# A change to a kernel

A Trainium2 kernel in raw Bass. Each change is traced through the code before it is run; then its result is given, and at the end why.

## The inputs

From the reference program:

~~~python
kernel_name = 'mk_flamingo_gated_d4_seqx_r8_2cd954'
~~~

The reference program's inputs, by name, type and shape:

~~~text
x: float32 [32, 64, 256]
ctx_2048: float32 [32, 64, 256]
mask_BxS2_bk0: bool [32, 64]
g_xattn: float32 [4]
g_ffn: float32 [4]
L0_ffn_gate_w: float32 [8, 256]
L0_ffn_w1: float32 [8, 256, 176]
L0_ffn_w3: float32 [8, 256, 176]
L0_ffn_w2: float32 [8, 176, 256]
L0_ffn_sw1: float32 [256, 352]
L0_ffn_sw3: float32 [256, 352]
L0_ffn_sw2: float32 [352, 256]
L1_xattn_Wq: float32 [256, 256]
L1_xattn_Wg: float32 [256, 256]
L1_xattn_bg: float32 [256]
L1_xattn_Wkv: float32 [512, 256]
L1_xattn_Wo: float32 [256, 256]
L1_ffn_router_w: float32 [8, 256]
L1_ffn_gate_w: float32 [8, 512, 256]
L1_ffn_up_w: float32 [8, 512, 256]
L1_ffn_down_w: float32 [8, 256, 512]
L2_xattn_Wq: float32 [256, 256]
L2_xattn_Wk: float32 [64, 256]
L2_xattn_Wv: float32 [64, 256]
L2_xattn_Wfc: float32 [256, 256]
L2_xattn_bfc: float32 [256]
L2_ffn_W1: float32 [7, 256, 256]
L2_ffn_Wg: float32 [7, 256, 256]
L2_ffn_W2: float32 [7, 256, 256]
L2_ffn_Ws1: float32 [256, 256]
L2_ffn_Wsg: float32 [256, 256]
L2_ffn_Ws2: float32 [256, 256]
L2_ffn_gate_w: float32 [256, 7]
L2_ffn_gate_b: float32 [7]
L2_ffn_biases: float32 [7]
L3_xattn_decay: float32 []
L3_xattn_W_in: float32 [256, 256]
L3_xattn_b_in: float32 [256]
L3_xattn_W_out: float32 [256, 256]
L3_xattn_b_out: float32 [256]
L3_xattn_gamma: float32 [256]
L3_xattn_beta: float32 [256]
L3_ffn_w1: float32 [1024, 256]
L3_ffn_w2: float32 [256, 1024]
~~~

## The kernel

This version passes the check below. Parts that the changes do not touch are left out, as marked.

~~~python
from contextlib import ExitStack
import numpy as np
import concourse.bass as bass
from concourse import mybir
ACT = mybir.ActivationFunctionType
ALU = mybir.AluOpType
AX = mybir.AxisListType
F32 = mybir.dt.float32
F32R = mybir.dt.float32r
BF16 = mybir.dt.bfloat16
F16 = mybir.dt.float16
I32 = mybir.dt.int32
# ... lines 13 to 15 left out
P = 128
D = 256
DC = D // P
BATCH, SEQ = 32, 64
TOK = BATCH * SEQ
TILES = TOK // P
BT = 4
BLK = BT * P
BLOCKS = TILES // BT
# ... lines 25 to 28 left out
PAIR = 2 * L0_I + 16
RAW = 4096
# ... lines 31 to 36 stand in the diff
L3_FREE = 7700
class Names:
    pass
def build_program(nc, io):
    ctx = ExitStack()
    with ctx:
# ... lines 43 to 57 left out
        ln_stat = sb("ln_stat", [P, TILES, 6])
        ln_mv = sb("ln_mv", [P, TILES, 2])
        ln_ve = sb("ln_ve", [P, TILES])
        ln_rstd = sb("ln_rstd", [P, TILES])
        xhi_at = nc.sbuf_base
# ... lines 63 to 67 left out
        ctx_sb = sb("ctx_sb", [P, BT, D])
        work_at = nc.sbuf_base
        work = sb("work", [P, WORK])
        raw = sb("raw", [P, RAW])
# ... lines 72 to 75 left out
        ahi = sb("ahi", [P, 2, BLK], F32R)
        alo = sb("alo", [P, 2, BLK], F32R)
# ... lines 78 to 80 left out
        def over(name, base, at, shape, dt=F32):
            return nc.alloc_sbuf_tensor_at(name, shape, dt, offset=base + 4 * at)
# ... lines 83 to 108 left out
        class Phase:
# ... lines 110 to 114 left out
            def of(self, names):
                assert len(names.split()) <= len(self.all)
                return self.all[:len(names.split())]
        early, late = Phase("early", 27), Phase("late", 32)
        def hold(eng, s, value):
            eng.wait_ge(s, value)
            eng.sem_inc(passed, 1)
        def linker(eng, s, base=0):
            count = [0]
# ... lines 124 to 139 left out
        mask_in = sb("mask_in", [P, TILES, P], U8)
# ... lines 141 to 167 left out
        norm_sems = sems("norm", "stat rstd xn tp hi lo")
        def next_stat(dve, t):
            dve.bn_stats(flat(ln_stat[:, ds(t, 1), :]), x_tile(t)).then_inc(norm_sems[0], 1)
        def make_norm(sublayer, parts=None, split=None, turn=0):
# ... lines 172 to 176 left out
            def vector_stats(dve):
                for t in range(TILES):
                    next_stat(dve, t)
            def vector_means(dve):
                dve.wait_ge(n.stat, sublayer * 2 * TILES + TILES)
                for t in range(TILES):
                    dve.bn_aggr(ln_mv[:, t, :], ln_stat[:, t, :]).then_inc(n.stat, 1)
            def gpsimd_rstd(pool, i):
                tiles = slice(i * BT, (i + 1) * BT)
                pool.tensor_scalar(ln_ve[:, tiles], ln_mv[:, tiles, 1], LN_EPS, 1.0, ALU.add, ALU.mult).then_inc(n.rstd, 1)
                pool.wait_ge(n.rstd, sublayer * TILES + i * BT + 1)
                pool.tensor_tensor(ln_rstd[:, tiles], ln_ve[:, tiles], neg_half[:, tiles], ALU.pow).then_inc(n.rstd, BT - 1)
            def gpsimd_stats(pool, blocks=range(BLOCKS)):
                for i in blocks:
                    pool.wait_ge(n.stat, sublayer * 2 * TILES + TILES + (i + 1) * BT)
                    gpsimd_rstd(pool, i)
# ... lines 193 to 216 left out
            def scalar(act, i, at=0):
                for c in range(DC):
                    act.wait_ge(n.tp, (n.first_tp + i) * DC + c + 1)
                    to = flat(xhi[:, c:c + 1, ds(i * BLK, BLK)]) if parts is None else parts[:, c, :]
                    act.activation(to, bank[at + c][:, :], ACT.Copy).then_inc(n.hi, 1)
# ... lines 222 to 228 left out
        scan.loaded, scan.masks, scan.keep, scan.chain = sems("scan", "loaded masks keep chain")
        scan.strip = sb("scan_strip", [P, 2 * BATCH - 2])
        scan.totals = sb("scan_totals", [1, BATCH])
        def make_scan():
# ... lines 233 to 237 left out
            def sync(sp):
                sp.dma_start(decay, io["L3_xattn_decay"].partition_broadcast(P)).then_inc(scan.loaded, 16)
# ... lines 240 to 245 left out
            def scalar(act):
                act.wait_ge(scan.loaded, 16)
                act.activation(decay, decay, ACT.Sigmoid).then_inc(scan.keep, 1)
# ... lines 249 to 266 left out
            def vector_weights(dve):
# ... lines 268 to 273 left out
                scan.ready = link.count[0]
# ... lines 275 to 280 left out
        def inside(t):
            return not isinstance(t, int) or 0 <= t < TILES
# ... lines 283 to 304 stand in the diff
                    if i:
                        x_sync(sp, i)
# ... lines 307 to 315 stand in the diff
                                   pattern=[[0, TILES], [-1, 2], [0, SEQ]], channel_multiplier=1).then_inc(s.same, 1)
                by_half = half_of.rearrange("h (b j) -> h b j", b=2)
                pool.affine_select(out=by_half, in_=by_half, compare_op=ALU.is_equal, fill=0.0, base=0,
                                   pattern=[[-1, 2], [0, SEQ]], channel_multiplier=1).then_inc(s.same, 1)
                for i in range(BLOCKS):
                    pool.wait_ge(norm.stat, (i + 1) * 2 * BT)
                    norm.gpsimd_rstd(pool, i)
# ... lines 323 to 327 left out
            def scalar(act):
                scalar_in(act, 0, 0)
                def step(t, k):
                    j = k % 2
                    if inside(t - 2):
                        act.wait_ge(s.probT_ps, t - 1)
                        if t == 2:
                            act.wait_ge(gates_set, 1)
                        act.activation(probT[:, j, :], TURN[j][:, 0:P], ACT.Copy, scale=gates[:, 0:1]).then_inc(s.probT, 1)
                    if inside(t + 1):
                        scalar_in(act, t + 1, k + 1)
                    if inside(t):
                        act.wait_ge(s.soft, t * SOFT + SOFT)
                        if t >= 2:
# ... lines 342 to 347 stand in the diff
                    hold(dve, s.in_ps, t - RING + 1)
                norm.vector_tile(dve, t, k, xn[:, k, :])
            def vector(dve):
                def stats(i):
                    dve.wait_ge(x_loaded[i], 16)
                    for t in range(i * BT, (i + 1) * BT):
                        next_stat(dve, t)
                    for k in range(BT):
                        t = i * BT + k
                        dve.wait_ge(norm.stat, i * 2 * BT + BT)
                        dve.bn_aggr(ln_mv[:, t, :], ln_stat[:, t, :]).then_inc(norm.stat, 1)
# ... lines 359 to 365 stand in the diff
                for t in range(2):
                    vector_norm(dve, t, t)
                masks()
                def step(t, k):
# ... lines 370 to 381 left out
                    if inside(t):
                        dve.wait_ge(s.soft, t * SOFT + 1)
                        dve.tensor_scalar(bias[:, j:j + 1], low_max[:, k:k + 1], D ** -0.5, None, ALU.mult).then_inc(s.soft, 1)
                    if inside(t - 2):
                        dve.wait_ge(s.sums, t * 2 - 3)
                        dve.scalar_tensor_tensor(scale[:, j:j + 1], low_max[:, k2:k2 + 1], BARRED / 16, inv[:, j:j + 1], ALU.is_lt, ALU.mult).then_inc(s.sums, 1)
# ... lines 388 to 433 left out
        def make_router(name, use, lay, experts, w_rows, dram_w, dram_b=None, dram_bias=None):
# ... lines 435 to 449 left out
            def sync(sp):
                if w_rows:
                    sp.dma_start(w_in[0:E, :], dram_w).then_inc(r.loaded, 16)
                else:
                    for c in range(DC):
                        sp.dma_start(w_in[:, c, :], dram_w[c * P:(c + 1) * P, :]).then_inc(r.loaded, 16)
                if dram_b is not None:
                    sp.dma_start(bias_in[:, 0, :], dram_b.partition_broadcast(P)).then_inc(r.loaded, 16)
                if dram_bias is not None:
                    sp.dma_start(bias_in[:, 1, :], dram_bias.partition_broadcast(P)).then_inc(r.loaded, 16)
# ... lines 460 to 513 left out
        def make_ternary():
            w = Names()
            E, I = 8, 512
            w.MAT = MAT = I * D // P
            HALF = MAT // 2
            size, total, chain, below_there, tern = whole_sems[1:6]
# ... lines 520 to 535 left out
            def sync(sp, i, matrices=range(3)):
                for m in matrices:
                    name = ("L1_ffn_gate_w", "L1_ffn_up_w", "L1_ffn_down_w")[m]
                    src = io[name][expert(i)].rearrange("(a p) k -> p a k", p=P)
                    to = raw_m[slot_of[i]][:, m, :].rearrange("p (a k) -> p a k", k=I if m == 2 else D)
                    sp.dma_start(to, src).then_inc(tern_raw[slot_of[i]], 16)
            def scalar(act, i, m, h):
                act.wait_ge(tern_raw[slot_of[i]], 48 * loads(i))
                act.activation(half(w.tern[:, expert(i)], i, m, h), half(raw_m[slot_of[i]], i, m, h), ACT.Abs,
                               accum_out=sums[:, m, h, expert(i):expert(i) + 1]).then_inc(size, 1)
# ... lines 546 to 641 left out
        def make_sorter(E, K, NT, EACH, use, gate, router, small, lay, p, rows, columns, biased, everywhere=False):
# ... lines 643 to 650 left out
            same, place, prod = lay(TILES, E), lay(TILES, E), lay(TILES, E)
# ... lines 652 to 847 left out
        def sorted_experts(name, sublayer, split, turn, gate, before, done, g, experts, top, inner, shared_inner, router_args, at,
                           load_shared, load_routed, steps_at, beside):
            E, K, I, SI, NT = experts, top, inner, shared_inner, g.NT
            KR = I // DC
            EACH = DC * 2 * I + DC * D
            DOWN_AT = DC * 2 * I
            chunks = [(q, min(P, SI - q)) for q in range(0, SI, P)]
            NC = len(chunks)
            UNITS = BLOCKS * NC
            used = 2 * DC * SI + NC * D
            FAR = -1e30
            lines = at["lines"](name)
# ... lines 860 to 869 stand in the diff
            s = Names()
            (
                s.here0, s.here1, s.here2, s.here3, s.in_ps, s.hi, s.lo, s.up, s.silu, s.act, s.turn_ps, s.ahi, s.alo, s.down, s.out,
                s.back0, s.back1, s.back2, s.back3, s.pair, s.acc
            ) = early.of("here0 here1 here2 here3 in_ps hi lo up silu act turn_ps ahi alo down out "
                         "back0 back1 back2 back3 pair acc")
            s.here, s.back = (s.here0, s.here1, s.here2, s.here3), (s.back0, s.back1, s.back2, s.back3)
            was_sent, was_gone = scattered[-1][0:4], scattered[-1][4:]
            scattered.append(tuple(was_sent[r] + 16 * K * len(range(r, TILES, LINES)) * (r < LINES) for r in range(4))
                             + tuple(was_gone[r] + 16 * len(range(r, NT, OUT_RING)) for r in range(OUT_RING)))
# ... lines 880 to 883 left out
            rhi = over(name + "_rhi", work_at, at["hi"], [P, E * EACH], F32R)
            rlo = over(name + "_rlo", work_at, at["lo"], [P, E * EACH], F32R)
            staging = at["staging"][:, 0:STAGES * EACH].rearrange("p (r n) -> p r n", r=STAGES)
            raw_s = over(name + "_raw_shared", work_at, at["raw_shared"], [P, used])[:, :]
            shi = over(name + "_shi", work_at, at["shi"], [P, used], F32R)
            slo = over(name + "_slo", work_at, at["slo"], [P, used], F32R)
            hidden = over(name + "_hidden", work_at, at["hidden"], [P, 4, BLK])
            whole_hi = over(name + "_ahi", work_at, at["ahi"], [P, 2, BLK], F32R)
            whole_lo = over(name + "_alo", work_at, at["alo"], [P, 2, BLK], F32R)
# ... lines 893 to 896 left out
            silu = over(name + "_silu", xhi_at, 1024, [P, 2, D])
# ... lines 898 to 900 left out
            y_out = over(name + "_y", xhi_at, 3072, [P, OUT_RING, D])
            y_back = over(name + "_back", xhi_at, 4096, [P, OUT_RING, K, 2, D])
# ... lines 903 to 906 left out
            value, index = small(K, TILES), small(K, TILES, dt=U32)
# ... lines 908 to 911 left out
            norm = make_norm(sublayer, split=split, turn=turn)
# ... lines 913 to 916 left out
            same, place, prod = lay(TILES, E), lay(TILES, E), lay(TILES, E)
# ... lines 918 to 921 left out
            R = bank[6][:, 0:(TILES + 1) * E].rearrange("p (t e) -> p t e", t=TILES + 1)
            def chosen(k):
# ... lines 924 to 938 stand in the diff
                    act.wait_ge(p.kept[i % 2], 16 * (i // 2))
                for k in range(BT):
                    t = i * BT + k
                    act.activation(through[i % 2][:, k, :], X[:, t, :], ACT.Identity, scale=ln_rstd[:, t:t + 1],
                                   bias=shift[:, t:t + 1]).then_inc(norm.xn, 1)
            def vector_shift(dve, i):
                tiles = slice(i * BT, (i + 1) * BT)
                dve.wait_ge(norm.rstd, sublayer * TILES + (i + 1) * BT)
                dve.scalar_tensor_tensor(shift[:, tiles], ln_mv[:, tiles, 0], -1.0, ln_rstd[:, tiles], ALU.mult, ALU.mult).then_inc(p.shift, 1)
            def up_w(w, mat, c, q):
                base = (mat * DC + c) * SI + chunks[q][0]
                return w[:, base:base + chunks[q][1]]
# ... lines 951 to 982 stand in the diff
                    sp.wait_ge(sent[t % LINES], sent_up_to(t))
                for j in range(NT):
                    if j >= AHEAD_IN:
                        sp.wait_ge(s.here[j % AHEAD_IN], 16 * (j // AHEAD_IN))
                    if j >= IN_RING:
                        sp.wait_ge(s.lo, j - IN_RING + 1)
                        sp.wait_ge(s.out, j - IN_RING + 1)
                    sp.dma_start(got[:, j % IN_RING, :], g.sorted[j * P:(j + 1) * P, :]).then_inc(s.here[j % AHEAD_IN], 16)
# ... lines 991 to 994 left out
                rows = g.outputs[0:K * TOK, :].rearrange("(k c q p) d -> c k p q d", k=K, q=2, p=P)
                for c in range(TILES // 2):
                    if c == OUT_RING:
                        beside.context_sync(sp)
                    if c >= OUT_RING:
                        sp.wait_ge(s.acc, c - OUT_RING + 1)
# ... lines 1001 to 1003 left out
            def gpsimd(pool):
# ... lines 1005 to 1011 stand in the diff
                pool.memset(maskb[:, TILES, :], 0.0).then_inc(p.ones, 1)
                pool.wait_ge(p.ones, 4)
# ... lines 1014 to 1026 stand in the diff
                pool.wait_ge(cleared, at["cleared"])
                def payload(t):
                    if t >= LINES:
                        pool.wait_ge(sent[t % LINES], sent_up_to(t - LINES))
                    pool.tensor_copy(lines[t % LINES][:, :, D:ROW], pay[:, t, :, :]).then_inc(p.lined, 1)
                payload(0)
                for t in range(TILES):
                    if t + 1 < TILES:
                        payload(t + 1)
                    if t and t % SCATTERED == 0:
# ... lines 1037 to 1039 left out
                    for k in range(K):
                        pool.indirect_dma_start(g.sorted, bass.IndirectOffsetOnAxis(ap=index[:, k, t:t + 1], axis=0),
                                                lines[t % LINES][:, k, :], None).then_inc(sent[t % LINES], 16)
                for j in range(NT):
                    pool.wait_ge(s.lo, j + 1)
                    if j == 0:
                        pool.sem_clear(late.range)
                    pool.wait_ge(s.out, j + 1)
                    pool.indirect_dma_start(g.outputs, bass.IndirectOffsetOnAxis(ap=dest[:, j:j + 1], axis=0),
                                            y_out[:, j % OUT_RING, :], None).then_inc(gone[j % OUT_RING], 16)
# ... lines 1050 to 1068 stand in the diff
                        router.scalar_keep(act, i - 3)
# ... lines 1070 to 1077 stand in the diff
                    act.activation(silu_s[0:m, u % 2, :], bank[u % 2][0:m, :], ACT.Silu).then_inc(p.silu, 1)
                    if u == 0:
                        act.wait_ge(router.soft, split + 1)
                        act.activation(ex[:, 1:K, :], ex[:, 1:K, :], ACT.Exp).then_inc(router.exp, 1)
                    act.wait_ge(p.hid, u + 1)
# ... lines 1083 to 1088 stand in the diff
                    if j < NT:
                        act.wait_ge(s.up, j + 1)
                        if j >= 2:
                            act.wait_ge(s.act, j - 1)
                        act.activation(silu[:, j % 2, 0:I], bank[2 + j % 2][:, 0:I], ACT.Silu).then_inc(s.silu, 1)
                    if 1 <= j <= NT:
                        i = j - 1
                        act.wait_ge(s.turn_ps, i + 1)
                        if i >= 2:
                            act.wait_ge(s.down, i - 1)
                        act.activation(aT_hi[0:KR, i % 2].rearrange("p c n -> p (c n)"), bank[4 + i % 2][0:KR, 0:DC * P], ACT.Copy).then_inc(s.ahi, 1)
                    if j + 2 < NT:
                        scalar_in(act, j + 2)
                    if j >= 2:
                        i = j - 2
                        act.wait_ge(s.down, i + 1)
# ... lines 1105 to 1138 left out
            def vector_pay(dve):
# ... lines 1140 to 1149 left out
                link.count[0] += K - 1
            def vector_places(dve):
# ... lines 1152 to 1156 left out
                link(dve.tensor_scalar(tiles_of, tiles_of, MAGIC, float(P), ALU.subtract, ALU.mult))
# ... lines 1158 to 1163 left out
                dve.tensor_copy(index, value).then_inc(p.where, 1)
            def vector_which(dve):
# ... lines 1166 to 1168 left out
                                       end[0:1].unsqueeze(1).to_broadcast([1, NT, E]), ALU.is_ge))
                link(dve.tensor_reduce(at_tile[0:1], ended[0:1], AX.X, ALU.add))
# ... lines 1171 to 1176 stand in the diff
                dve.tensor_tensor(xT_lo[:, j % 2].rearrange("p c n -> p (c n)"), bank[j % 2][:, 0:DC * P],
# ... lines 1178 to 1195 stand in the diff
                for u in range(UNITS):
                    q = u % NC
                    m = chunks[q][1]
                    dve.wait_ge(p.silu, u + 1)
                    dve.wait_ge(p.up2, u + 1)
                    dve.tensor_tensor(act_s[0:m, u % 2, :], silu_s[0:m, u % 2, :], bank[2 + u % 2][0:m, :], ALU.mult).then_inc(p.hid, 1)
# ... lines 1202 to 1207 stand in the diff
                        all_steps[step](dve)
                vector_shared(dve, BLOCKS - 1)
                for j in range(2):
                    vector_low(dve, j)
                for j in range(NT + 1):
                    if j < NT:
                        dve.wait_ge(s.silu, j + 1)
                        if j >= 2:
                            dve.wait_ge(s.turn_ps, j - 1)
                        dve.tensor_tensor(act32[:, j % 2, 0:I], silu[:, j % 2, 0:I], bank[2 + j % 2][:, I:2 * I], ALU.mult).then_inc(s.act, 1)
                    if j >= 1:
                        i = j - 1
                        dve.wait_ge(s.ahi, i + 1)
                        beside.scale(dve, j, bank[4 + i % 2])
                        dve.tensor_tensor(aT_lo[0:KR, i % 2].rearrange("p c n -> p (c n)"), bank[4 + i % 2][0:KR, 0:DC * P],
                                          aT_hi[0:KR, i % 2].rearrange("p c n -> p (c n)").bitcast(F32), ALU.subtract).then_inc(s.alo, 1)
# ... lines 1224 to 1226 left out
                for c in range(TILES // 2 + 1):
                    if c < TILES // 2:
                        dve.wait_ge(s.pair, c + 1)
                        dve.tensor_tensor(flat(X[:, 2 * c:2 * c + 2, :]), flat(X[:, 2 * c:2 * c + 2, :]), two(c, 0), ALU.add).then_inc(s.acc, 1)
# ... lines 1231 to 1276 left out
            def tensor_in(pe, j):
                pe.wait_ge(s.here[j % AHEAD_IN], 16 * (j // AHEAD_IN + 1))
                if j >= 2:
                    pe.wait_ge(s.lo, j - 1)
# ... lines 1281 to 1283 left out
            def tensor(pe):
# ... lines 1285 to 1293 left out
                pe.wait_ge(router.kept, router.all_kept)
                hold(pe, p.lo0, 1)
                for u in range(UNITS + 1):
                    if u < UNITS:
                        tensor_up(pe, u)
                    if u == 1:
                        tensor_ranks(pe)
# ... lines 1301 to 1307 stand in the diff
                def expert_of(j):
                    where[j] = pe.value_load(weights_of[0:1, j:j + 1], min_val=0, max_val=(E - 1) * EACH)
# ... lines 1310 to 1312 left out
                for j in range(NT + 2):
                    if j < NT:
                        pe.wait_ge(s.lo, j + 1)
# ... lines 1316 to 1318 left out
                        for c in range(DC):
                            for x, w in ((xT_hi, rhi), (xT_lo, rhi), (xT_hi, rlo)):
# ... lines 1321 to 1351 left out
        def layer0_experts(before, done):
            EXPERTS, SHARED = 8, 2 * L0_I
            left = SHARED - 2 * P
            def load_shared(sp, to, signal):
# ... lines 1356 to 1358 left out
                down = to[:, 2 * DC * SHARED:].rearrange("p (q d) -> p q d", d=D)
# ... lines 1360 to 1363 left out
            def load_routed(sp, e, to, signal):
                up = to[:, 0:DC * 2 * L0_I].rearrange("p (c m i) -> p c m i", c=DC, m=2)
                for mat, w in enumerate(("L0_ffn_w1", "L0_ffn_w3")):
                    sp.dma_start(up[:, :, mat, :], io[w][e].rearrange("(c p) i -> p c i", p=P)).then_inc(signal, 16)
                down = to[0:L0_I // DC, DC * 2 * L0_I:].rearrange("p (c d) -> p c d", c=DC)
                sp.dma_start(down, io["L0_ffn_w2"][e].rearrange("(c p) d -> p c d", c=DC)).then_inc(signal, 16)
# ... lines 1370 to 1373 left out
            at = dict(hi=0, lo=9728, staging=raw[:, :], shi=23696, hidden=26000, raw_shared=26000, slo=28304, scratch=30608, scratch_size=2304,
                      ahi=32912, alo=33936, staging_free=(gated_sems[2], 1), cleared=32, lines=lines)
# ... lines 1376 to 1396 left out
        def layer1_attention(before, done):
# ... lines 1398 to 1426 left out
            IN, KEYQ, VAL, SUM, NUM, OUT = bank[0], bank[1], bank[2], (bank[3], bank[4]), bank[5], bank[6]
# ... lines 1428 to 1438 left out
            def sync(sp):
                for t in range(RING - 1, TILES):
                    if t >= RING:
                        load_context(sp, (t,))
                    if t == RING - 1:
                        sp.wait_ge(weight.turned, was.turned + 4)
                        ternary.sync(sp, 6)
                    if t == RING + 4:
                        sp.wait_ge(ternary.tern_there, 5 * ternary.PER)
                        ternary.sync(sp, 7)
# ... lines 1449 to 1663 left out
            def scalar(act, i):
                act.wait_ge(n.tp, n.first + i + 1)
                for c in range(DC):
                    act.activation(dst[:, c, i * BLK:(i + 1) * BLK], bank[6 + c][:, :], ACT.Copy, bias=-MAGIC).then_inc(n.turned, 1)
# ... lines 1668 to 1672 left out
        def layer1_experts(before, done):
            E, K, I = 8, 2, 512
            IC = I // P
            NT = K * TILES + E - 1
            MAT, EACH = ternary.MAT, 3 * ternary.MAT
# ... lines 1678 to 1732 left out
            shift, peak_x, step, rate_x, square = lay(TILES), lay(BT), lay(TILES), lay(TILES), lay(BT)
# ... lines 1734 to 1856 left out
            def vector_shift(dve, i):
                tiles = slice(i * BT, (i + 1) * BT)
                dve.wait_ge(norm.rstd, 3 * TILES + (i + 1) * BT)
                dve.scalar_tensor_tensor(shift[:, tiles], ln_mv[:, tiles, 0], -1.0, ln_rstd[:, tiles], ALU.mult, ALU.mult).then_inc(p.shift, 1)
# ... lines 1861 to 2030 left out
        def layer2_attention(before, done):
# ... lines 2032 to 2072 left out
            raw = over("a2_raw", work_at, ternary.slot_at[0], [P, 9 * D])
# ... lines 2074 to 2077 left out
            SOFT, IN, TURN, READ, OUT = (bank[0], bank[1], bank[4], bank[6]), bank[2], bank[3], bank[5], bank[7]
# ... lines 2079 to 2092 left out
            def early_sync(sp):
                sp.wait_ge(whole_used.tern_signal, whole_used.tern)
                sp.dma_start(raw_q, io["L2_xattn_Wq"].rearrange("(a p) k -> p a k", p=P)).then_inc(weight.loaded, 16)
                sp.dma_start(raw_f, io["L2_xattn_Wfc"].rearrange("(a p) k -> p a k", p=P)).then_inc(weight.loaded, 16)
                sp.dma_start(raw_k[0:GD, :], io["L2_xattn_Wk"]).then_inc(weight.loaded, 16)
                sp.dma_start(raw_v[0:GD, :], io["L2_xattn_Wv"]).then_inc(weight.loaded, 16)
                sp.dma_start(raw_b, io["L2_xattn_bfc"].partition_broadcast(P)).then_inc(weight.loaded, 16)
                tiles = io["ctx_2048"].rearrange("b s d -> (b s) d").rearrange("(t p) d -> t p d", p=P)
                for k in range(RING):
                    sp.dma_start(ctx_in[:, k, :], tiles[k]).then_inc(ctx_here[k], 16)
# ... lines 2103 to 2111 left out
            def sync(sp):
                tiles = io["ctx_2048"].rearrange("b s d -> (b s) d").rearrange("(t p) d -> t p d", p=P)
                layer2_weights.sync_first(sp)
                for i in range(1, TILES // RING):
                    for k in range(RING):
                        sp.wait_ge(s.ctx_ps, (i - 1) * (RING // PT) + k // PT + 1)
                        sp.dma_start(ctx_in[:, k, :], tiles[i * RING + k]).then_inc(ctx_here[k], 16)
                layer2_weights.sync_late(sp)
# ... lines 2120 to 2414 left out
        def layer2_experts(before, done):
            E, K, I = 7, 3, 256
            IC = I // P
            NT = K * TILES + E - 1
            UP_COLS, DOWN_AT = 2 * I, DC * 2 * I
            EACH = DOWN_AT + IC * D
            UNITS = BLOCKS * IC
            STAGES, PIECES = 5, 3
            PIECE = EACH // PIECES
# ... lines 2424 to 2448 left out
            rhi = over("f2_rhi", work_at, L2_WEIGHTS, [P, E * EACH], F32R)
            rlo = over("f2_rlo", work_at, L2_WEIGHTS + E * EACH, [P, E * EACH], F32R)
            staging = over("f2_staging", xhi_at, 0, [P, STAGES, EACH])
            raw_s = over("f2_raw_shared", work_at, 0, [P, EACH])
            hidden = over("f2_hidden", work_at, 0, [P, 4, BLK])
            shi = over("f2_shi", work_at, 2048, [P, EACH], F32R)
# ... lines 2455 to 2469 left out
            silu = over("f2_silu", xhi_at, 1024, [P, 2, I])
# ... lines 2471 to 2478 left out
            shift = lay(TILES)
            through = (xn, ctx_sb)
            def load(sp, up_gate_down, to, signal):
# ... lines 2482 to 2484 left out
                down = to[:, DOWN_AT:].rearrange("p (c d) -> p c d", c=IC)
                sp.dma_start(down, up_gate_down[2].rearrange("(c p) d -> p c d", p=P)).then_inc(signal, 16)
            LOADS = 3 * 16
            def routed(sp, e, signal):
                load(sp, [io[name][e] for name in ("L2_ffn_W1", "L2_ffn_Wg", "L2_ffn_W2")], staging[:, e % STAGES, :], signal)
# ... lines 2490 to 2496 left out
            def gpsimd_weights(pool, e):
# ... lines 2498 to 2501 left out
                for h in range(PIECES):
                    here, there = slice(e * EACH + h * PIECE, e * EACH + (h + 1) * PIECE), slice(h * PIECE, (h + 1) * PIECE)
                    pool.tensor_copy(rhi[:, here], staging[:, e % STAGES, there]).then_inc(p.hi, 1)
                for h in range(PIECES):
                    here, there = slice(e * EACH + h * PIECE, e * EACH + (h + 1) * PIECE), slice(h * PIECE, (h + 1) * PIECE)
# ... lines 2507 to 2515 left out
            def sync(sp):
                router.sync(sp)
                sp.wait_ge(*before)
                load(sp, [io[name] for name in ("L2_ffn_Ws1", "L2_ffn_Wsg", "L2_ffn_Ws2")], raw_s[:, :], p.shared)
                for i in range(BLOCKS):
                    sp.wait_ge(norm.xn, (norm.first + i) * BT + BT)
                    sp.dma_start(tokens.rearrange("(i k p) d -> i p k d", k=BT, p=P)[i], through[i % 2][:, :, :]).then_inc(p.kept[i % 2], 16)
                sp.wait_ge(s.up, 2)
                layer3_lead.sync(sp)
                layer3_lead.sync_sizes(sp)
                sync_combine(sp, K, NT, outputs, y_back, s, gone_up_to)
# ... lines 2527 to 2786 left out
        def make_whole_weights():
            w = Names()
            I = 1024
            IC = I // P
            MAT = I * D // P
# ... lines 2792 to 2810 left out
            def sync(sp):
                for m, name in ((UP, "L3_ffn_w1"), (DOWN, "L3_ffn_w2")):
                    sp.dma_start(raw_m[:, m, :].rearrange("p (a k) -> p a k", k=I if m == DOWN else D),
                                 io[name].rearrange("(a p) k -> p a k", p=P)).then_inc(whole.raw, 16)
# ... lines 2815 to 2824 left out
            def vector_means(dve):
                dve.wait_ge(whole.total, was.total + 16)
                links.append(linker(dve, whole.chain, was.chain))
                link = links[0]
                link(dve.tensor_reduce(w.mean, all_sums.rearrange("p (q m) -> p m q", m=2), AX.X, ALU.add))
                link(dve.tensor_scalar(w.mean, w.mean, 1.0 / (I * D), QUANT_EPS, ALU.mult, ALU.max))
                link(dve.reciprocal(per_mean, w.mean))
                link(dve.tensor_scalar(w.out_factor, w.mean[:, DOWN:DOWN + 1], gates[:, 7:8], None, ALU.mult))
# ... lines 2833 to 2859 left out
        def layer3_attention(before, done):
# ... lines 2861 to 2865 left out
            stat, mean_var, var_eps, rstd, shift = lay(TILES, 6), lay(TILES, 2), lay(TILES), lay(TILES), lay(TILES)
# ... lines 2867 to 2888 left out
            def sync(sp):
                pass
# ... lines 2891 to 2910 left out
            def scalar(act):
                def norm_block(i):
                    act.wait_ge(s.affine, 3 + i)
                    for t in range(i * BT, (i + 1) * BT):
                        act.activation(y[:, t, :], X[:, t, :], ACT.Identity, scale=ln_rstd[:, t:t + 1], bias=shift[:, t:t + 1]).then_inc(s.normed, 1)
                for i in range(BLOCKS):
                    norm_block(i)
                whole.scalar_keep(act)
# ... lines 2919 to 2978 left out
        def layer3_experts(before, done):
            I = 1024
            IC = I // P
# ... lines 2982 to 2988 left out
            gelu_scale, shift = lay(TILES), lay(TILES)
# ... lines 2990 to 3001 left out
            def sync(sp):
                with sp.Fori(0, BLOCKS) as i:
                    sp.wait_ge(s.acc, was.acc + i * BT + BT)
                    sp.dma_start(block_of(io["out"], i), X[:, ds(i * BT, BT), :]).then_inc(stored, 16)
                sp.wait_ge(stored, 16 * BLOCKS)
# ... lines 3007 to 3038 left out
            def vector_shift(dve, T, k):
                j = slice(k % 2, k % 2 + 1)
                hold(dve, s.pair, was.pair + T * 2 + 1)
                dve.reciprocal(rate[:, j], unit[:, j]).then_inc(s.rate, 1)
                dve.tensor_scalar(out_scale[:, k % BT:k % BT + 1], unit[:, j], out_factor, None, ALU.mult).then_inc(s.pair, 1)
                dve.wait_ge(s.rate, was.rate + T + 1)
                hold(dve, s.turned, was.turned + T - 1)
                dve.tensor_scalar(shifted[:, k % 2, :], hidden[:, k % 2, :], rate[:, j], MAGIC, ALU.mult, ALU.add).then_inc(s.shifted, 1)
# ... lines 3047 to 3075 left out
            def scalar(act):
# ... lines 3077 to 3086 left out
                def step(i, more):
                    for k in range(BT):
                        T = i * BT + k
# ... lines 3090 to 3093 left out
            def vector(dve):
# ... lines 3095 to 3104 left out
                def step(i, more):
                    for k in range(BT):
                        T = i * BT + k
# ... lines 3108 to 3118 left out
            def tensor(pe):
# ... lines 3120 to 3126 left out
                def step(i, more):
                    for k in range(BT):
                        T = i * BT + k
# ... lines 3130 to 3196 left out
~~~

## The check

Each version is built for the chip and then run in the instruction-level simulator with its race detector on. The run must end, and the outputs must be finite and agree with the reference within bounds. A version can fail by a data race, a semaphore race, a deadlock, NaN or inf, wrong values, a read of memory that it has not written, or a refusal by the build. The simulator fills memory that was never written with NaN and refuses most reads of bytes that still belong to an earlier tile.

## Change 1, to the kernel above

~~~diff
--- before.py
+++ after.py
@@ -31,6 +31,7 @@
 SPLIT = 2 * DC * 3 * P + 3 * D
 SYNC, GPSIMD, SCALAR, VECTOR, TENSOR = range(5)
 WORK = 19600
+L0_FREE = 6080
 L1_RAW = 14000
 L2_WEIGHTS = 11800
 L3_SMALL = 6144
@@ -283,22 +284,23 @@
         def every_tile(eng, step):
             for t in range(TILES + 2):
                 step(t, t % RING)
+        layer0_lead = Names()
         def layer0_attention(before, done):
             lay = Layout()
-            context = lay(TILES, D)
-            same_batch, half_of = lay(TILES, P)[0:2], lay(P, dt=BF16)[0:2]
-            allowed, barred = lay(TILES, P)[0:2], lay(TILES, P, dt=BF16)[0:2]
+            context = over("a0_context", xhi_at, DC * TOK, [P, TILES, D])[:, :, :]
+            allowed, half_of = lay(TILES, P)[0:2], lay(P, dt=BF16)[0:2]
+            barred = lay(TILES, P, dt=BF16)[0:2]
             inT = lay(2, 2 * DC, P)
             prob, probT = lay(2, P), lay(2, P)
             low_max, bias, total, inv, scale = lay(RING), lay(2), lay(RING), lay(2), lay(2)
-            assert lay.at <= L1_RAW, lay.at
+            assert lay.at <= L0_FREE, lay.at
             norm = make_norm(0)
             s = Names()
             (
                 s.same, s.mask, s.ctx0, s.ctx1, s.ctx2, s.ctx3, s.in_ps, s.inT, s.score_ps, s.soft, s.exp, s.probT_ps, s.probT, s.sums, s.out
             ) = early.of("same mask ctx0 ctx1 ctx2 ctx3 in_ps inT score_ps soft exp probT_ps probT sums out")
             s.ctx = (s.ctx0, s.ctx1, s.ctx2, s.ctx3)
-            SOFT, BARRED = 2, 16e30
+            SOFT, BARRED, CASTS_FROM = 2, 16e30, 6
             IN, SCORE, TURN, OUT = bank[0:2], bank[2:4], bank[4:6], bank[6:8]
             def sync(sp):
                 for i in range(BLOCKS):
@@ -307,9 +309,10 @@
                     sp.dma_start(context[:, i * BT:(i + 1) * BT, :], block_of(io["ctx_2048"], i)).then_inc(s.ctx[i], 16)
                     if i == 0:
                         mask_sync(sp)
+                layer0_lead.sync(sp)
             def gpsimd(pool):
-                flat_same = same_batch.rearrange("h t (b j) -> h t b j", b=2)
-                pool.memset(same_batch, 1.0).then_inc(s.same, 1)
+                flat_same = allowed.rearrange("h t (b j) -> h t b j", b=2)
+                pool.memset(allowed, 1.0).then_inc(s.same, 1)
                 pool.memset(half_of, 1.0).then_inc(s.same, 1)
                 pool.wait_ge(s.same, 2)
                 pool.affine_select(out=flat_same, in_=flat_same, compare_op=ALU.is_equal, fill=0.0, base=0,
@@ -342,6 +345,8 @@
                             act.wait_ge(s.probT_ps, t - 1)
                         act.activation(prob[:, j, :], SCORE[j][:, 0:P], ACT.Exp, scale=D ** -0.5, bias=bias[:, j:j + 1],
                                        accum_out=total[:, k:k + 1]).then_inc(s.exp, 1)
+                    if CASTS_FROM <= t < CASTS_FROM + layer0_lead.CASTS:
+                        layer0_lead.scalar(act, t - CASTS_FROM)
                 every_tile(act, step)
             def vector_norm(dve, t, k):
                 if not isinstance(t, int) or t >= RING:
@@ -359,7 +364,7 @@
                 def masks():
                     dve.wait_ge(small_loaded, 48)
                     dve.wait_ge(s.same, 4)
-                    dve.tensor_tensor(allowed, mask_in[0:2], same_batch, ALU.mult).then_inc(s.mask, 1)
+                    dve.tensor_tensor(allowed, allowed, mask_in[0:2], ALU.mult).then_inc(s.mask, 1)
                     dve.wait_ge(s.mask, 1)
                     dve.tensor_scalar(barred, allowed, BARRED, -BARRED, ALU.mult, ALU.add).then_inc(s.mask, 1)
                 stats(0)
@@ -860,10 +865,10 @@
             LINES = len(lines)
             p = Names()
             (
-                p.kept0, p.kept1, p.raw, p.hi0, p.lo0, p.stage0, p.stage1, p.stage2, p.hi, p.hi_late, p.lo, p.shift,
+                p.kept0, p.kept1, p.raw, p.hi0, p.lo0, p.stage0, p.stage1, p.stage2, p.hi, p.lo_late, p.lo, p.shift,
                 p.up1, p.up2, p.silu, p.hid, p.ahi, p.alo, p.down, p.acc,
                 p.ones, p.mask, p.ranks, p.chain, p.paid, p.where, p.which, p.lined, p.rows0, p.rows1, p.rows2, p.rows3
-            ) = late.of("kept0 kept1 raw hi0 lo0 stage0 stage1 stage2 hi hi_late lo shift up1 up2 silu hid ahi alo down acc "
+            ) = late.of("kept0 kept1 raw hi0 lo0 stage0 stage1 stage2 hi lo_late lo shift up1 up2 silu hid ahi alo down acc "
                         "ones mask ranks chain paid where which lined rows0 rows1 rows2 rows3")
             p.kept, p.stage, p.rows = (p.kept0, p.kept1), (p.stage0, p.stage1, p.stage2), (p.rows0, p.rows1, p.rows2, p.rows3)
             STAGES = 3
@@ -924,15 +929,11 @@
                 return picked[:, k, :].rearrange("p (t e) -> p t e", t=TILES)
             through = (xn, ctx_sb)
             shift = lay(TILES)
-            ON_VECTOR = range(STAGES, STAGES + 3)
-            LOW_PARTS, SCATTERED = 4, 4
-            def high_there(eng, e):
-                if e in ON_VECTOR:
-                    eng.wait_ge(p.hi_late, e - ON_VECTOR[0] + 1)
-                else:
-                    eng.wait_ge(p.hi, e + 1 - len([x for x in ON_VECTOR if x < e]))
-            def staged(eng, e):
-                eng.wait_ge(p.stage[e % STAGES], 16 * load_routed.count * (e // STAGES + 1))
+            LOW_PARTS, SCATTERED, LATE_AT = 4, 4, (7, 9)
+            HIGH_BEHIND, LOW_BEHIND = {0: 3, 1: 4, 2: 5, 6: 6, 8: 7}, {1: 3, 2: 4, 3: 5, 7: 6, 9: 7}
+            ORDER = tuple((n + E - STAGES) % E for n in range(E))
+            def staged(eng, n):
+                eng.wait_ge(p.stage[n % STAGES], 16 * load_routed.count * (n // STAGES + 1))
             def scalar_norm(act, i):
                 act.wait_ge(p.shift, i + 1)
                 if i >= 2:
@@ -951,32 +952,47 @@
             def down_w(w, q):
                 base = 2 * DC * SI + q * D
                 return w[0:chunks[q][1], base:base + D]
-            def sync(sp):
+            def routed(sp, n):
+                load_routed(sp, ORDER[n], staging[:, n % STAGES, :], p.stage[n % STAGES])
+            def early_sync(sp):
                 router.sync(sp)
                 sp.wait_ge(*at["staging_free"])
                 load_shared(sp, raw_s, p.raw)
-                def routed(e):
-                    if e >= STAGES:
-                        sp.wait_ge(p.lo, (e - STAGES + 1) * LOW_PARTS)
-                    load_routed(sp, e, staging[:, e % STAGES, :], p.stage[e % STAGES])
+                for n in range(STAGES):
+                    routed(sp, n)
+            SHARED_PARTS, HIGH_PARTS = 4, 2
+            def scalar_high(act, n, x=0, parts=1):
+                e, size = ORDER[n], EACH // parts
+                staged(act, n)
+                act.activation(rhi[:, e * EACH + x * size:e * EACH + (x + 1) * size], staging[:, n % STAGES, x * size:(x + 1) * size],
+                               ACT.Copy).then_inc(p.hi, HIGH_PARTS // parts)
+            def early_scalar(act, x):
+                if x < SHARED_PARTS:
+                    act.wait_ge(p.raw, 16 * load_shared.count)
+                    part = slice(x * used // SHARED_PARTS, (x + 1) * used // SHARED_PARTS)
+                    act.activation(shi[:, part], raw_s[:, part], ACT.Copy).then_inc(p.hi0, 1)
+                else:
+                    scalar_high(act, (x - SHARED_PARTS) // HIGH_PARTS, (x - SHARED_PARTS) % HIGH_PARTS, HIGH_PARTS)
+            layer0_lead.sync, layer0_lead.scalar, layer0_lead.CASTS = early_sync, early_scalar, SHARED_PARTS + STAGES * HIGH_PARTS
+            def sync(sp):
                 def keep(i):
                     sp.wait_ge(norm.xn, (norm.first + i) * BT + BT)
                     sp.dma_start(g.tokens.rearrange("(i k p) d -> i p k d", k=BT, p=P)[i], through[i % 2][:, :, :]).then_inc(p.kept[i % 2], 16)
-                for e in range(STAGES):
-                    routed(e)
-                keep(0)
-                keep(1)
-                for i in range(2, BLOCKS):
-                    routed(i + 1)
+                for i in range(BLOCKS):
                     keep(i)
-                for e in range(STAGES + BLOCKS - 2, E):
-                    routed(e)
+                for n in range(STAGES, 2 * STAGES):
+                    sp.wait_ge(p.lo, (n - STAGES + 1) * LOW_PARTS)
+                    routed(sp, n)
                 for i in range(2):
                     sp.wait_ge(p.kept[i], 16 * 2)
                 sp.wait_ge(norm.tp, (norm.first_tp + BLOCKS) * DC)
                 for t in range(TILES):
                     if t >= LINES:
                         sp.wait_ge(sent[t % LINES], sent_up_to(t - LINES))
+                    if t in LATE_AT:
+                        n = 2 * STAGES + LATE_AT.index(t)
+                        sp.wait_ge(p.lo_late, n - 2 * STAGES + 1)
+                        routed(sp, n)
                     rows = g.tokens[t * P:(t + 1) * P, :].unsqueeze(1).to_broadcast([P, K, D])
                     sp.dma_start(lines[t % LINES][:, :, 0:D], rows).then_inc(p.rows[t % LINES], 16)
                 for t in range(TILES - LINES, TILES):
@@ -1005,7 +1021,9 @@
                 pool.wait_ge(*before)
                 pool.sem_clear(early.range)
                 router.gpsimd(pool)
-                norm.gpsimd_stats(pool)
+                for i in range(BLOCKS):
+                    pool.wait_ge(norm.stat, sublayer * 2 * TILES + (i + 1) * 2 * BT)
+                    norm.gpsimd_rstd(pool, i)
                 pool.iota(row_int, [[TOK, K], [P, TILES]], base=0, channel_multiplier=1).then_inc(p.ones, 1)
                 pool.iota(at_int, [[P, NT]], base=0, channel_multiplier=0).then_inc(p.ones, 1)
                 pool.iota(rank_int, [[-1, E]], base=E, channel_multiplier=0).then_inc(p.ones, 1)
@@ -1014,13 +1032,14 @@
                 pool.tensor_copy(pay[:, :, :, 0].rearrange("p t k -> p k t"), row_int).then_inc(p.ones, 1)
                 pool.tensor_copy(at_tile, at_int).then_inc(p.ones, 1)
                 pool.tensor_copy(by_rank, rank_int).then_inc(p.ones, 1)
-                pool.wait_ge(p.hi0, 1)
+                pool.wait_ge(p.hi0, SHARED_PARTS)
                 pool.tensor_tensor(slo[:, :], raw_s, shi[:, :].bitcast(F32), ALU.subtract).then_inc(p.lo0, 1)
-                for e in range(E):
-                    high_there(pool, e)
+                for n in range(STAGES):
+                    e = ORDER[n]
+                    pool.wait_ge(p.hi, HIGH_PARTS * (n + 1))
                     for h in range(LOW_PARTS):
                         here = slice(e * EACH + h * EACH // LOW_PARTS, e * EACH + (h + 1) * EACH // LOW_PARTS)
-                        pool.tensor_tensor(rlo[:, here], staging[:, e % STAGES, h * EACH // LOW_PARTS:(h + 1) * EACH // LOW_PARTS],
+                        pool.tensor_tensor(rlo[:, here], staging[:, n % STAGES, h * EACH // LOW_PARTS:(h + 1) * EACH // LOW_PARTS],
                                            rhi[:, here].bitcast(F32), ALU.subtract).then_inc(p.lo, 1)
                 pool.wait_ge(p.paid, 1)
                 pool.wait_ge(p.where, 1)
@@ -1050,19 +1069,12 @@
                 for c in range(TILES // 2):
                     pool.wait_ge(s.back[c % OUT_RING], 16 * K * (c // OUT_RING + 1))
                     pool.tensor_tensor(two(c, 0), two(c, 0), two(c, 1), ALU.add).then_inc(s.pair, 1)
-            def scalar_high(act, e):
-                staged(act, e)
-                act.activation(rhi[:, e * EACH:(e + 1) * EACH], staging[:, e % STAGES, :], ACT.Copy).then_inc(p.hi, 1)
             def scalar(act):
                 act.wait_ge(*before)
-                act.wait_ge(p.raw, 16 * load_shared.count)
-                act.activation(shi[:, :], raw_s, ACT.Copy).then_inc(p.hi0, 1)
                 act.wait_ge(cleared, at["cleared"])
                 for i in range(BLOCKS + 2):
                     if i < BLOCKS:
                         scalar_norm(act, i)
-                    if i < STAGES:
-                        scalar_high(act, i)
                     if 1 <= i <= BLOCKS:
                         norm.scalar(act, i - 1, (i - 1) % 2 * DC)
                     if 3 <= i:
@@ -1070,8 +1082,6 @@
                     if 2 <= i:
                         router.scalar_logits(act, i - 2)
                 router.scalar_keep(act, BLOCKS - 1)
-                for e in range(ON_VECTOR[-1] + 1, E):
-                    scalar_high(act, e)
                 for u in range(UNITS):
                     m = chunks[u % NC][1]
                     act.wait_ge(p.up1, u + 1)
@@ -1083,6 +1093,8 @@
                     if u >= 2:
                         act.wait_ge(p.down, u - 1)
                     act.activation(whole_hi[0:m, u % 2, :], act_s[0:m, u % 2, :], ACT.Copy).then_inc(p.ahi, 1)
+                    if u in HIGH_BEHIND:
+                        scalar_high(act, HIGH_BEHIND[u])
                 for j in range(2):
                     scalar_in(act, j)
                 for j in range(NT + 2):
@@ -1171,6 +1183,10 @@
                 dve.tensor_scalar(weights_of[0:1], at_tile[0:1], E - 1.0, float(EACH), ALU.min, ALU.mult).then_inc(p.which, 1)
             all_steps = dict(which=vector_which)
             all_steps.update(powers=scan.vector_steps[0], series=scan.vector_steps[1], weights=scan.vector_steps[2])
+            def vector_low_weights(dve, n):
+                here = slice(ORDER[n] * EACH, (ORDER[n] + 1) * EACH)
+                dve.wait_ge(p.hi, HIGH_PARTS * (n + 1))
+                dve.tensor_tensor(rlo[:, here], staging[:, n % STAGES, :], rhi[:, here].bitcast(F32), ALU.subtract).then_inc(p.lo_late, 1)
             def vector_low(dve, j):
                 dve.wait_ge(s.hi, j + 1)
                 dve.tensor_copy(dest[:, j:j + 1], got[:, j % IN_RING, D:D + 1])
@@ -1178,18 +1194,18 @@
                                   xT_hi[:, j % 2].rearrange("p c n -> p (c n)").bitcast(F32), ALU.subtract).then_inc(s.lo, 1)
             def vector(dve):
                 dve.wait_ge(*before)
-                if norm.stats_here:
-                    norm.vector_stats(dve)
-                norm.vector_means(dve)
                 for i in range(BLOCKS):
-                    vector_shift(dve, i)
+                    for t in range(i * BT, (i + 1) * BT):
+                        next_stat(dve, t)
+                    dve.wait_ge(norm.stat, sublayer * 2 * TILES + i * 2 * BT + BT)
+                    for t in range(i * BT, (i + 1) * BT):
+                        dve.bn_aggr(ln_mv[:, t, :], ln_stat[:, t, :]).then_inc(norm.stat, 1)
+                    if i:
+                        vector_shift(dve, i - 1)
                 router.vector_weights(dve)
+                vector_shift(dve, BLOCKS - 1)
                 for i in range(BLOCKS):
                     norm.vector_rest(dve, i, i % 2 * DC)
-                    if i:
-                        e = ON_VECTOR[i - 1]
-                        staged(dve, e)
-                        dve.tensor_copy(rhi[:, e * EACH:(e + 1) * EACH], staging[:, e % STAGES, :]).then_inc(p.hi_late, 1)
                 vector_choose(dve)
                 vector_places(dve)
                 vector_pay(dve)
@@ -1202,6 +1218,8 @@
                     dve.wait_ge(p.ahi, u + 1)
                     dve.tensor_tensor(whole_lo[0:m, u % 2, :], act_s[0:m, u % 2, :], whole_hi[0:m, u % 2, :].bitcast(F32),
                                       ALU.subtract).then_inc(p.alo, 1)
+                    if u in LOW_BEHIND:
+                        vector_low_weights(dve, LOW_BEHIND[u])
                     if u and (u - 1) % NC == NC - 1:
                         vector_shared(dve, (u - 1) // NC)
                     for step in steps_at.get(u, ()):
@@ -1301,7 +1319,8 @@
                     if u:
                         tensor_down(pe, u - 1)
                 hold(pe, p.which, 1)
-                hold(pe, p.lo, E * LOW_PARTS)
+                hold(pe, p.lo, STAGES * LOW_PARTS)
+                hold(pe, p.lo_late, E - STAGES)
                 hold(pe, p.hid, UNITS)
                 hold(pe, p.acc, TILES)
                 where = {}
~~~

### Trace

1. Hunks in order.
   - `L0_FREE = 6080` and an empty `layer0_lead` are added.
   - Attention 0: `context` moves to `xhi_at` + 4096 words. `same_batch` merges into `allowed`. The assert becomes 6080. `CASTS_FROM = 6`.
   - Attention sync, gpsimd, scalar and masks: `layer0_lead.sync` and `layer0_lead.scalar` are called, and the mask multiply is done in place.
   - Experts: `p.hi_late` becomes `p.lo_late`. `ORDER`, `LATE_AT` and the two BEHIND maps are added. Loads and casts of the shared weights and the first three experts move into attention.
   - `sync` reloads three experts after the keeps and two among the row loads. Pool subtracts three experts and DVE subtracts five.
   - Stats go block by block on DVE and Pool. PE holds `p.lo` at 12 and `p.lo_late` at 5.

2. Sizes. `lo=9728` with 8 experts gives EACH 1216, so I is 176 and SI is 352. The chunks are 128, 128 and 96, so NC is 3 and UNITS is 12. `used` = 1408 + 768 = 2176. Three stages take 3648 of the 4096 words of `raw`. `shi` covers 23696 to 25872, and `raw_s` covers 26000 to 28176.

3. Does an early cast overwrite attention data? `ORDER` = 5,6,7,0,1,2,3,4. Positions 0 to 2 write `rhi` words 6080 to 9728. The layout holds `allowed` 2048, `half_of` 64, `barred` 1024, `inT` 1024, `prob` and `probT` 512, and small columns of 14. That is about 4686 words, under 6080 with room for padding. The new assert closes the overlap for everything in this layout.

4. Is `context` safe at its new place? It needs 16*256 = 4096 words, from 4096 to 8192 past `xhi_at`. The expert phase puts `y_back` at the same offset. `y_out` runs 3072 to 4096, so OUT_RING is 4, and `y_back` spans 4*2*2*256 = 4096 words if K is 2. `f2_staging` also runs to 7680 from `xhi_at`, so the space exists. Attention's norm writes `xn[:, k, :]`, not this area. Expert writers start behind `dve.wait_ge(*before)` and `act.wait_ge(*before)`.

5. What else lives at `shi` during attention? Offsets 23696, 26000, 28304 and 30608 are 2304 apart, which is SPLIT, and 32912 is the global `ahi`. Lines 72 to 75 thus look like four split buffers. The printed part of attention 0 shows transposes, scores and probabilities from `inT` and `context`, with no projection weights. The declarations and other early users are left out, so a conflict there is neither shown nor excluded.

6. Masks. Pool fills `allowed` and `half_of` (two increments), then two affine selects bring `s.same` to 4. DVE waits for 4, then multiplies `allowed` by `mask_in[0:2]` in place. This is elementwise with matching start partitions. `barred` waits `s.mask` 1. The in-place form loses nothing, since the old `same_batch` is not read later in the shown code.

7. Early casts. CASTS = 4 + 3*2 = 10, at t = 6 to 15, inside the 18 steps. x = 0 waits `p.raw` and writes 544 of the 2176 words; x = 3 ends at 2176. x = 4 and 5 cast expert 5 in halves of 608 and raise `p.hi` to 2; x = 9 raises it to 6. Full casts add `HIGH_PARTS // 1` = 2. Pool waits 2, 4, 6; DVE waits 8 to 16. The counts agree.

8. Does dropping `before` from these casts lose an order? Data comes from DMAs issued behind `staging_free`, and Act waits for their full counts. Any preparation of `raw` signalled by `gated_sems[2]` is therefore ordered through SP. Who raises it is left out. The old SP stream already waited on it without `before`, but Act now depends on it at t = 6, so a late setter would block. No printed line shows one.

9. Staging reuse. n = 3, 4, 5 wait `p.lo` 4, 8, 12, which are Pool's last reads of slots 0, 1, 2; the high casts were complete before them. n = 6 waits `p.lo_late` 1, DVE's read of n = 3 in slot 0. n = 7 waits 2, slot 1. The `staged` values are 1, 2 and 3 times the load count, and each earlier load has completed before the next begins.

10. Deadlock in the unit loop? Act casts n = 3, 4, 5 after u = 0, 1, 2, and DVE subtracts them after u = 1, 2, 3. Their loads need only keeps and Pool's early work. n = 6 is cast at Act u = 6 and read by DVE at u = 7. Its load sits before row tile 7, needing scattered tile 7 - LINES and `p.lo_late` 1 from u = 1. n = 7 is cast at u = 8, read at u = 9, and loaded before tile 9. Pool starts its scatters after `p.paid` and `p.where`, which DVE signals before the loop. Lines 1037 to 1039 are left out, so whether they wait on a late unit cannot be seen. The visible chain has no cycle.

11. Stats. Sublayer 1 starts at 32. Block 0: four `bn_stats` reach 36, DVE waits 36, and four `bn_aggr` reach 40. Pool waits 32 + 8 = 40. Block 3 ends at 64, Pool's last wait. `vector_shift(0)` follows block 1 and waits `rstd` 16 + 4, which Pool raises by 1 + 3. Pool runs `router.gpsimd` first, as before, when DVE also waited on rstd ahead of `router.vector_weights`. The removed `if norm.stats_here` matters only if an earlier sublayer made these stats. The setting is left out, and the attention lines shown call `next_stat` only for their own input.

12. Clearing `late`. Pool clears after `s.lo` 1. That follows Act's and DVE's unit loops, including the `p.hi` 16 wait, and SP's `p.lo_late` waits precede its first `got` load. PE's holds replace one hold at the same place and add another, so the input chain stays behind them. `p.stage` increments end before their casts. The phase still has 32 names.

13. Coverage for PE. `p.lo` 12 covers experts 5, 6, 7; `p.lo_late` 5 covers 0 to 4. Each `rlo` subtraction follows its `rhi` cast. `slo` waits `p.hi0` 4, and PE holds `p.lo0`. `hidden` over `raw_s` is written only after units that follow this hold.

14. Names. `layer0_lead` is filled when `sorted_experts` is built and read when the engine programs are traced. `layer3_lead.sync` is also called inside a `sync` body. The layer call order is left out.

15. Weighing. No printed line gives a certain fault. The riskiest access is the early write of `rhi` while attention still runs; `assert lay.at <= L0_FREE` closes it, since ORDER starts at word 6080. The remaining doubts are unseen owners of the `shi` area, the setter of `staging_free`, and Pool's hidden wait between scatters. A pass is forecast.

Verdict before the run: it passes the check (chance of passing: 73 in 100).

### Result

The version failed with a data race.

~~~text
RaceCondition: Single-core race (core 0)
WRITE(f0_lines_60) without proper synchronization with prior op READ(ctx_sb) that updates late_1 to 32, but this WRITE only waited on late_1 >= 16. The prior op is SDMA packets on HWDGE queue of SP (qSPDynamicHW) engines 0,1,2,3,4,5,6,7,8,9,10,11,12,13,14,15 (#32 on engine 0).
Prior Instruction I-173 :  SP DMACopy wait:S[norm_xn]>=32 out=[dt.float32@f0_tokens_set+393216:[[256, 128], [32768, 4], [1, 256]]] in=[dt.float32@ctx_sb_set:[[1024, 128], [256, 4], [1, 256]]] queue=qSPDynamicHW mode=Copy oob_is_err=True cce_op=AluOpType.bypass single_packet=False ant_dge_precooked=True  update:S[late_1]+=16
Current Instruction I-722 :  PL TensorCopy out=[dt.float32@f0_lines_60_set+772:[[1548, 128], [258, 2], [1, 2]]] in=[dt.float32@f0_places_80_set+4:[[392, 128], [1, 4]]]  update:S[late_27]++1
~~~

## Trying a fix

Offset 393216 is 3*512*256, so the reader is `keep(3)`: it copies `ctx_sb` to `g.tokens` and takes `p.kept[1]` (late_1) to 32. The writer is Pool's `payload(1)`, source offset 4 being `pay` tile 1; its line shares bytes with `ctx_sb`. The 16 comes from Act's wait in `scalar_norm(3)`, which covers `keep(1)` only. Before the change Pool also subtracted experts whose loads followed `keep(3)` on SP's rings, so their arrival implied its read was over. Now Pool stops at `range(STAGES)`, loaded before every keep; `p.paid` and `p.where` precede the later casts. SP's waits for 32 guard its row loads, not Pool. Pool must wait itself, before `payload(0)`, on both counters, since `keep(2)` on `xn` lost the same order.

~~~diff
--- before.py
+++ after.py
@@ -1045,4 +1045,6 @@
                 pool.wait_ge(p.where, 1)
                 pool.wait_ge(cleared, at["cleared"])
+                for i in range(2):
+                    pool.wait_ge(p.kept[i], 16 * 2)
                 def payload(t):
                     if t >= LINES:
~~~

Each counter gets two keeps of 16, so 32 means that all the keeps' reads of `xn` and `ctx_sb` have ended before any payload write. The keeps need only `norm.xn`, whose chain uses Pool work far earlier, so no cycle arises. Pool clears `late` after these waits. What remains is a later fault hidden by this stop: Pool's left-out wait between scatters, or another order that the dropped subtractions supplied. A pass is likelier than not. Chance of passing: 77 in 100.

The patched version passed the check.

The run confirms that the two waits remove the reported race and leave no other fault that the check finds; the patched version was not run on a chip. The patch cures the fault: Pool's payloads now follow all four keeps. It gives up only the overlap of the first payloads with keeps still in flight. The try was too strict in saying that Pool must wait on both counters. `keep(3)` follows `keep(2)` on the same queue with the same split over the engines, so `p.kept[1]` at 32 already shows that the read of `xn` in `keep(2)` is over. No run tried that wait alone, and no printed line shows a payload over `xn`.

## Why change 1 failed

The deciding rule, from the message and the Trainium skill's page "DMA: Bandwidth & Descriptors", is that a full completion count shows a DMA finished. Where only the earlier DMA's read matters, a later load can stand in for it if it has packets on every ring that the earlier DMA used, since within one ring a later packet's write comes after an earlier packet's read; the removed subtractions rested on that. A chip has no order here either: tokens could be stored with payload in them. This was not run on a chip.

The trace in hindsight. Step 10 left a question out. It met Pool's scatters behind `p.paid` and `p.where` and asked only about deadlock, never whether `payload(0)` and `payload(1)` may write. Step 9 checked the moved loads only for staging reuse, so no step listed what else `high_there(pool, e)` for experts loaded after the keeps had given Pool. Step 15 then wrongly named the early `rhi` write as the riskiest access, and its forecast of a pass was wrong.

The address overlap is not in the printed code, but the code signals it. SP runs `sp.wait_ge(p.kept[i], 16 * 2)`, and then a wait on `norm.tp`, before writing rows into `lines`. In `payload(0)` and `payload(1)` Pool writes the other columns of the first two lines with no such wait. Asking who tells Pool that both kept counts reached 32 would have found nobody; the patched version answers it with Pool's own waits.

The counts in steps 2, 7 and 11 and the staging order in step 9 hold.

To carry over. When a change takes away an engine's wait on late DMA loads, be it direct or through another engine, list the earlier DMAs on the same rings whose reads the wait implied were over. Then check each later write, by that engine or by one ordered only through it, into memory those DMAs read, especially where another engine waits for them explicitly.
